# A change to a kernel

A Trainium2 kernel in raw Bass. Each change is traced through the code before it is run; then its result is given, and at the end why.

## The inputs

From the reference program:

~~~python
kernel_name = 'mk_gnn_preln_d1_gnn_r8_7d2c9c'
~~~

The reference program's inputs, by name, type and shape:

~~~text
x: float32 [6250, 128]
src: int32 [100000]
dst: int32 [100000]
edge_type_8: int32 [100000]
node_type_8: int32 [6250]
L0_gnn_Wk: float32 [2, 8, 128, 128]
L0_gnn_Wq: float32 [2, 8, 128, 128]
L0_gnn_Wv: float32 [2, 8, 128, 128]
L0_gnn_Wa: float32 [2, 8, 128, 128]
L0_gnn_pri: float32 [2, 8, 8]
L0_gnn_Watt: float32 [2, 8, 8, 16, 16]
L0_gnn_Wmsg: float32 [2, 8, 8, 16, 16]
L0_gnn_skip: float32 [2, 8]
L0_gnn_ln_g: float32 [2, 128]
L0_gnn_ln_b: float32 [2, 128]
L0_gnn_Wff: float32 [128, 128]
L0_gnn_bff: float32 [128]
~~~

## The kernel

This version passes the check below. Parts that the changes do not touch are left out, as marked.

~~~python
import concourse.bass as bass
from concourse import mybir
from contextlib import ExitStack
F32 = mybir.dt.float32
BF16 = mybir.dt.bfloat16
I32 = mybir.dt.int32
ALU = mybir.AluOpType
ACT = mybir.ActivationFunctionType
AX = mybir.AxisListType
P = 128
N = 6250
E = 100000
D = 128
H = 8
HS = D // H
TN = 8
R = 8
L = 2
NT = 50
NP = NT * P
G = 14
GH = G * H
B = 56
U = 4
T = B * G
EP = T * P
Q = 112
K7 = T // Q
W = K7 * P
NB = 16
BIG = 1e30
# ... lines 32 to 42 left out
def constants(nc, sb, sem):
    c = {}
    c["ident"] = sb("ident", [P, P])
    c["row"] = sb("row_iota", [P, P])
    c["before"] = sb("before", [P, P])
    c["ones"] = sb("ones", [P, P])
    c["tile_mask"] = sb("tile_mask", [GH, G])
    c["head_of_row"] = sb("head_of_row", [GH, H])
# ... lines 51 to 56 stand in the diff
        def _(pool):
# ... lines 58 to 64 stand in the diff
            g.affine_select(out=c["before"][:, :], in_=one[:, :], compare_op=ALU.is_ge, fill=0.0, base=-1,
                            pattern=[[1, P]], channel_multiplier=-1).then_inc(made, 1)
            g.affine_select(out=c["head_of_feature"][:, :], in_=one[0:H, :], compare_op=ALU.is_ge, fill=0.0,
# ... lines 68 to 81 stand in the diff
                                    c["ident"][0:GH, 0:GH].rearrange("p (g h) -> p h g", h=H),
                                    axis=AX.X, op=ALU.add).then_inc(copied, 1)
    return c
def edge_lists(nc, sem, dst, src, etype, edge_dst, edge_key, unsorted):
    full = E // W
    rest = E - full * W
    loaded, filled, keyed, stored, counted, summed = (sem(f"lists_{x}") for x in (
        "loaded", "filled", "keyed", "stored", "counted", "summed"))
    with ExitStack() as st:
        sb = lambda n, s, d=F32: st.enter_context(nc.sbuf_tensor(n, s, d))
# ... lines 92 to 94 left out
        ps = st.enter_context(nc.psum_tensor("l_ps", [1, 1], F32))
# ... lines 96 to 131 left out
def edge_sort(nc, c, sem, edge_dst, edge_key, unsorted, slots):
    s = Signals(sem, "sort")
    C1, C2 = 10, 6
    with ExitStack() as st:
        sb = lambda n, sh, d=F32: st.enter_context(nc.sbuf_tensor(f"s_{n}", sh, d))
        dst, key = sb("dst", [P, T], I32), sb("key", [P, T], I32)
        dstf, number = sb("dstf", [P, T]), sb("number", [P, T])
        after, diag, same = sb("after", [P, P]), sb("diag", [P, P]), sb("same", [P, P])
        zero, count, run = sb("zero", [P, NT]), sb("count", [P, NT]), sb("run", [P, NT])
        col, rank, total, held, place = (sb(n, [P, 1]) for n in ("col", "rank", "total", "held", "place"))
        idx, key_c, to, to1 = (sb(n, [P, 1], I32) for n in ("idx", "key_c", "to", "to1"))
        ps = st.enter_context(nc.psum_tensor("s_ps", [P, P], F32))
# ... lines 144 to 150 left out
        with nc.Block() as block:
# ... lines 152 to 168 left out
                    def then(ins, wait=True):
                        k[0] += 1
                        ins.then_inc(s["dv"], 1)
                        if wait:
                            dve.wait_ge(s["dv"], at + k[0])
# ... lines 174 to 178 left out
                    then(v.tensor_tensor(after[:, :], after[:, :], c["ident"][:, :], ALU.subtract))
# ... lines 180 to 186 left out
                        then(v.tensor_scalar(diag[:, :], c["ident"][:, :], col[:, 0:1], None, ALU.mult))
# ... lines 188 to 220 left out
                    nc.tensor.matmul(ps1[:, :], c["before"][:, :], run[:, NT - 1:NT], start=True, stop=True).then_inc(s["pe"], 1)
            @block.gpsimd
            def _(pool):
                g = nc.gpsimd
                at = lambda ap: bass.IndirectOffsetOnAxis(ap=ap[:, 0:1], axis=0)
                def ready():
                    pool.sem_inc(s["go"], 1)
                with where_unsorted(pool):
# ... lines 229 to 241 left out
                    with pool.Fori(0, T) as t:
# ... lines 243 to 247 left out
                        g.indirect_dma_start(out=edge_dst.rearrange("(e o) -> e o", o=1), out_offset=at(to1), in_=idx[:, :],
                                             in_offset=None).then_inc(s["put"], 16)
                        g.indirect_dma_start(out=edge_key.rearrange("(e o) -> e o", o=1), out_offset=at(to), in_=key_c[:, :],
                                             in_offset=None).then_inc(s["put"], 16)
                        pool.wait_ge(s["put"], (t * 2 + T + 2) * 16)
                        ready()
                    pool.wait_ge(s["put"], 16 * 3 * T)
                    ready()
def edge_tables(nc, c, sem, x, ntype, edge_dst, edge_key, tab, scratch):
    s = Signals(sem, "tables")
    with ExitStack() as st:
        sb = lambda n, sh, d=F32: st.enter_context(nc.sbuf_tensor(n, sh, d))
        cur, prev, key, lo_i, hi_i = (sb(f"e_{n}", [Q, W], I32) for n in ("cur", "prev", "key", "lo_i", "hi_i"))
        start, cid, rank, keyf, lo, hi = (sb(f"e_{n}", [Q, W]) for n in ("start", "cid", "rank", "keyf", "lo", "hi"))
        base, w0 = sb("e_base", [Q, 1]), sb("e_w0", [Q, K7])
        w0_i = sb("e_w0_i", [Q, K7], I32)
# ... lines 264 to 273 stand in the diff
        xr = sb("e_xr", [P, NT, XW])
        ps_t = [st.enter_context(nc.psum_tensor(f"e_ps_t{u}", [P, K7 + 1, P], F32)) for u in range(2)]
        ps_h = st.enter_context(nc.psum_tensor("e_ps_h", [P, NT], F32))
        ps_s = st.enter_context(nc.psum_tensor("e_ps_s", [P, 256], F32))
# ... lines 278 to 284 stand in the diff
                sp.dma_start(cur[:, :], edge_dst[1:EP + 1].rearrange("(p w) -> p w", w=W)).then_inc(s["loaded"], 16)
                sp.dma_start(prev[:, :], edge_dst[0:EP].rearrange("(p w) -> p w", w=W)).then_inc(s["loaded"], 16)
                sp.dma_start(key[:, :], edge_key.rearrange("(p w) -> p w", w=W)).then_inc(s["loaded"], 16)
# ... lines 288 to 294 left out
                w0_d = scratch["w0"].rearrange("(b s) -> b s", s=NB)
                with nc.allow_non_contiguous_dma(reason="a few words, once"):
                    sp.dma_start(w0_d[:, 0:K7], w0_i[0:Q:2, :]).then_inc(s["stored"], 16)
                    sp.dma_start(w0_d[:, K7:G], w0_i[1:Q:2, :]).then_inc(s["stored"], 16)
                    sp.dma_start(w0_d[:, G:NB], w0_i[0:Q:2, 0:NB - G]).then_inc(s["stored"], 16)
# ... lines 300 to 306 stand in the diff
                rank_d = scratch["rank"].rearrange("(b g o e) -> g o b e", g=G, e=P, o=1)
                for g in range(G):
                    sp.dma_start(lrb[g * H:(g + 1) * H, :, :], rank_d[g].to_broadcast([H, B, P])).then_inc(s["lrb_in"], 16)
                sp.wait_ge(s["rows_in"], 48)
            @block.vector
            def _(dve):
                v = nc.vector
                n = [0]
                def did(ins):
                    ins.then_inc(s["dv"], 1)
                    n[0] += 1
                def then(ins):
                    did(ins)
                    dve.wait_ge(s["dv"], n[0])
# ... lines 321 to 326 left out
                did(v.tensor_copy(hi[:, :], hi_i[:, :]))
                then(v.tensor_tensor_scan(cid[:, :], start[:, :], start[:, :], 0.0, ALU.add, ALU.max))
                dve.wait_ge(s["pe"], 1)
                then(v.tensor_scalar(cid[:, :], cid[:, :], ps_s[0:Q, 0:1], -1.0, ALU.add, ALU.add))
                c3 = cid[:, :].rearrange("p (k e) -> p k e", e=P)
                r3 = rank[:, :].rearrange("p (k e) -> p k e", e=P)
                s3 = start[:, :].rearrange("p (k e) -> p k e", e=P)
# ... lines 334 to 350 stand in the diff
                    v.tensor_tensor(hot_lo[u][:, :, :], row_b[:, :].rearrange("p (o e) -> p o e", o=1).to_broadcast([P, G, P]),
                                    lo_t[:, bass.ds(b * G, G)].rearrange("p (g o) -> p g o", o=1).to_broadcast([P, G, P]),
                                    ALU.is_equal).then_inc(s["hot"], 1)
                hots(0, 0, None)
                hots(1, 1, None)
                with dve.Fori(1, HALF) as i:
                    hots(i * 2, 0, i)
                    hots(i * 2 + 1, 1, i)
                dve.wait_ge(s["counted"], B + 1)
# ... lines 360 to 406 left out
            def _(act):
                def hots(b, u, i):
# ... lines 409 to 414 left out
                    nc.scalar.activation(hot_hi[u][:, :, :], off, ACT.Relu, bias=c["ones"][:, 0:1], scale=-1.0).then_inc(s["hot_hi"], 1)
                hots(0, 0, None)
                hots(1, 1, None)
                with act.Fori(1, HALF) as i:
# ... lines 419 to 421 left out
            def _(pool):
                g = nc.gpsimd
                g.memset(xr[:, :, :], 0.0).then_inc(s["filled"], 1)
# ... lines 425 to 430 stand in the diff
                        pool.wait_ge(s["hot_hi"], b - 1)
                    g.tensor_tensor(off_hi[u][:, :, :], row_b[:, 0:NT].rearrange("p (o e) -> p o e", o=1).to_broadcast([P, G, NT]),
                                    hi_t[:, bass.ds(b * G, G)].rearrange("p (g o) -> p g o", o=1).to_broadcast([P, G, NT]),
# ... lines 434 to 444 left out
def node_stage(nc, c, s, put_out, spent, l, tab, scratch, acc, weights, out):
    q_out, h_out = ([s[f"{x}_out{u}"] for u in range(2)] if l < L else None for x in "qh")
    first, last = l == 0, l == L
    PAIRS = NT // 2
    P2 = 2 * P
    HALF_R = R * 2 * HS
# ... lines 451 to 454 left out
    with ExitStack() as st:
        sb = lambda n, sh, d=F32: st.enter_context(nc.sbuf_tensor(f"n{l}_{n}", sh, d))
        pb = lambda n, sh: st.enter_context(nc.psum_tensor(f"n{l}_{n}", sh, F32))
# ... lines 458 to 474 left out
        ids = [sb(f"ids{u}", [P, 1], I32) for u in range(2)]
        ps_turn = pb("ps_turn", [P, 2, 256])
        if not last:
# ... lines 478 to 484 left out
            ps_kv, ps_q, ps_rel = pb("ps_kv", [P, 2, P2]), pb("ps_q", [P, 2, 256]), pb("ps_rel", [P, 4, 2, HALF_R])
# ... lines 486 to 490 left out
        def over(engine, step):
            start, stop = 1, PAIRS - 4
            for p in range(-LIN, start):
                step(p, p % 2, p // 2)
            with engine.Fori(0, (stop - start) // 2) as i:
                for n in range(2):
                    step(i * 2 + (start + n), (start + n) % 2, i + (start + n) // 2)
            for p in range(stop, PAIRS):
                step(p, p % 2, p // 2)
        def real(p):
            return not isinstance(p, int) or 0 <= p < PAIRS
        def early(p, n):
            return isinstance(p, int) and p < n
        def pair(a, p):
            return a[:, bass.ds(p * 2, 2), :]
# ... lines 506 to 514 left out
        with nc.Block() as block:
# ... lines 516 to 519 left out
                def did(ins):
                    ins.then_inc(s["dv"], 1)
                    n[0] += 1
                def then(ins):
                    did(ins)
                    dve.wait_ge(s["dv"], n[0])
# ... lines 526 to 572 left out
                    def then(ins, wait=True):
                        k[0] += 1
                        ins.then_inc(s["norm"], 1)
                        if wait:
                            dve.wait_ge(s["norm"], p * NORM + k[0])
# ... lines 578 to 660 left out
                    load(xr[:, :, :], tiles(scratch["rows"]), s["rows"])
# ... lines 662 to 728 left out
                def turned(p, u):
                    act.wait_ge(s["turn"], p + 1)
                    if not early(p, 2):
                        act.wait_ge(s["y_ps"], p * 2 - 2)
                    a.activation(ht[u][:, :, :], ps_turn[:, 0, :].rearrange("p (t n) -> p t n", t=2), ACT.Copy).then_inc(s["ht"], 1)
# ... lines 734 to 756 left out
            def _(pe):
# ... lines 758 to 771 left out
                def turn(p, u):
                    pe.wait_ge(s["norm"], (p + 1) * NORM)
                    if not early(p, 1):
                        pe.wait_ge(s["ht"], p)
                    for j in range(2):
                        ins = t_.transpose(ps_turn[:, 0, j * P:(j + 1) * P], final[u][:, j, :],
                                           c["ident"][:, :])
                    ins.then_inc(s["turn"], 1)
# ... lines 780 to 795 left out
                def related(p, j):
# ... lines 797 to 802 left out
                    for a in range(2):
                        for q in range(4):
                            rows = slice(q * 32, (q + 1) * 32)
                            ins = t_.matmul(ps_rel[:, q, a, :], kv_t[rows, a, j * P:(j + 1) * P],
# ... lines 807 to 839 left out
            def _(pool):
# ... lines 841 to 843 left out
                def put(i, u, peeled=False):
# ... lines 845 to 852 left out
                    pool.sem_inc(s["go"], 1)
                    if last:
                        g.indirect_dma_start(out=out[:, :], out_offset=bass.IndirectOffsetOnAxis(ap=ids[u][:, :], axis=0),
                                             in_=y[u][:, :], in_offset=None, bounds_check=N - 1, oob_is_err=False).then_inc(put_out[u], 16)
                    else:
                        g.indirect_dma_start(out=scratch["kv"].rearrange("(n r) d -> n (r d)", r=R),
                                             out_offset=bass.IndirectOffsetOnAxis(ap=ids[u][:, :], axis=0),
                                             in_=kv[u][:, :, :, :].rearrange("p r a d -> p (r a d)"), in_offset=None).then_inc(put_out[u], 16)
                put(0, 0, True)
                put(0, 1, True)
                with pool.Fori(1, NT // 2) as i:
                    for u in range(2):
                        put(i, u)
                for u in range(2):
# ... lines 867 to 885 stand in the diff
        carry = [sb(f"carry{u}", [H, G + 1]) for u in range(2)]
        into, top1, delta, grown = (sb(n, [H, G]) for n in ("into", "top1", "delta", "grown"))
# ... lines 888 to 894 stand in the diff
        for_dve, for_act = pb("ps_dve", [P, 512]), pb("ps_act", [P, 512])
        score_t, ends_ps, into_ps = for_dve[0:GH, 0:P], for_dve[0:H, 128:128 + 2 * G], for_dve[0:GH, 160:161]
        exp_ps, scale_ps = for_act[:, 0:GH], for_act[:, 128:128 + G]
        def over(engine, body, after, count=B):
            for j in range(U):
                body(0, j, j)
            with engine.Fori(1, count // U) as i:
                for j in range(U):
                    body(i, j, i * U + j)
            if after:
                after()
        def in_flight(i, j, b):
            whole = isinstance(b, int)
            return tuple(None if whole and not 0 <= b - n < B else (b - n, (j - n) % U) for n in range(3))
        def early(b, n):
            return isinstance(b, int) and b < n
        def windows(engine, regs, b, g):
# ... lines 912 to 922 stand in the diff
                        sp.wait_ge(s["spread"], (b - 1) * NF)
# ... lines 924 to 976 stand in the diff
                                 axis=AX.X).then_inc(s["score"], 1)
                def own_maxima(b):
                    dve.wait_ge(s["score_t"], b + 1)
                    dve.wait_ge(s["seam"], b + 1)
                    v.tensor_tensor_scan(fwd[:, :], seam[:, 0:P], score_t, -BIG, ALU.add, ALU.max).then_inc(s["chain"], 1)
                    dve.wait_ge(s["chain"], b * CHAIN + 1)
                    v.tensor_tensor_scan(top[:, ::-1], seam[:, 1:P + 1][:, ::-1], fwd[:, ::-1], -BIG, ALU.add, ALU.max).then_inc(s["chain"], 1)
                    dve.wait_ge(s["chain"], b * CHAIN + 2)
                    v.tensor_tensor(ends[:, :, :], c["tile_mask"][:, :].rearrange("p (o g) -> p o g", o=1).to_broadcast([GH, 2, G]),
# ... lines 986 to 993 stand in the diff
                    v.tensor_tensor_scan(ca[:, 1:G + 1], tab["pass"][:, bass.ds(b * G, G)], ends_ps[:, G:2 * G],
                                         cb[:, G:G + 1], ALU.add, ALU.max).then_inc(s["chain"], 1)
                    dve.wait_ge(s["chain"], b * CHAIN + 4)
                    v.tensor_tensor(into[:, :], ca[:, 0:G], tab["new"][:, bass.ds(b * G, G)], ALU.add).then_inc(s["chain"], 1)
                    dve.wait_ge(s["chain"], b * CHAIN + 5)
                    v.tensor_tensor(top1[:, :], into[:, :], ends_ps[:, 0:G], ALU.max).then_inc(s["chain"], 1)
                    v.tensor_tensor(into_x[:, :, :], into[:, :].rearrange("p (g o) -> p g o", o=1).to_broadcast([H, G, H]),
                                    c["ident"][0:H, 0:H].rearrange("p (o h) -> p o h", o=1).to_broadcast([H, G, H]),
                                    ALU.mult).then_inc(s["carry"], 1)
                    dve.wait_ge(s["chain"], b * CHAIN + 6)
                    v.tensor_tensor(delta[:, :], into[:, :], top1[:, :], ALU.subtract).then_inc(s["scale"], 1)
                def shift(b):
                    dve.wait_ge(s["carry_ps"], b + 1)
                    v.tensor_tensor_scan(m[:, :], seam[:, 0:P], top[:, :], into_ps, ALU.add, ALU.max).then_inc(s["chain"], 1)
                    dve.wait_ge(s["chain"], b * CHAIN + 7)
# ... lines 1009 to 1043 stand in the diff
                over(dve, step, end, B - U)
                dve.wait_ge(s["column"], T)
            @block.scalar
# ... lines 1047 to 1071 stand in the diff
                    a.activation(seam[:, :], tab["seam"][:, bass.ds(b, 1), :].rearrange("p o e -> p (o e)"),
# ... lines 1073 to 1104 stand in the diff
                over(act, step, end)
# ... lines 1106 to 1177 stand in the diff
                over(pe, step, end)
CHAIN = 7
def gnn(nc: bass.Bass, x, src, dst, edge_type_8, node_type_8, Wk, Wq, Wv, Wa, pri, Watt, Wmsg, skip, ln_g, ln_b,
        Wff, bff, out):
    weights = dict(Wk=Wk, Wq=Wq, Wv=Wv, Wa=Wa, pri=pri, Watt=Watt, Wmsg=Wmsg, skip=skip, ln_g=ln_g, ln_b=ln_b,
# ... lines 1183 to 1196 stand in the diff
        tab["pass"] = sb("tile_pass_sb", [H, T], BF16)
        unsorted = sb("unsorted", [1, 1], I32)
        edge_lists(nc, sem, dst, src, edge_type_8, edge_dst, edge_key, unsorted)
        edge_sort(nc, c, sem, edge_dst, edge_key, unsorted, dram("dst_slots", [NP, 1]))
        edge_tables(nc, c, sem, x, node_type_8, edge_dst, edge_key, tab, scratch)
        acc = sb("acc", [P, 2, NP])
# ... lines 1203 to 1224 left out
~~~

## The check

Each version is built for the chip and then run in the instruction-level simulator with its race detector on. The run must end, and the outputs must be finite and agree with the reference within bounds. A version can fail by a data race, a semaphore race, a deadlock, NaN or inf, wrong values, a read of memory that it has not written, or a refusal by the build. The simulator fills memory that was never written with NaN and refuses most reads of bytes that still belong to an earlier tile.

## Change 1, to the kernel above

~~~diff
--- before.py
+++ after.py
@@ -51,6 +51,7 @@
     c["head_of_feature"] = sb("head_of_feature", [H, D])
     c["type_iota"] = sb("type_iota", [P, TN])
     c["type_iota_i"] = sb("type_iota_i", [P, P], I32)
+    c["number_i"], c["number"] = sb("number_i", [P, 1], I32), sb("number", [P, 1])
     made, copied = sem("constants_made"), sem("constants_copied")
     with nc.Block() as block:
         @block.gpsimd
@@ -58,7 +59,8 @@
             g = nc.gpsimd
             g.memset(c["ones"][:, :], 1.0).then_inc(made, 1)
             g.iota(c["type_iota_i"][:, :], [[1, P]], base=0, channel_multiplier=0).then_inc(made, 1)
-            pool.wait_ge(made, 2)
+            g.iota(c["number_i"][:, :], [[0, 1]], base=0, channel_multiplier=1).then_inc(made, 1)
+            pool.wait_ge(made, 3)
             one = c["ones"]
             g.affine_select(out=c["ident"][:, :], in_=one[:, :], compare_op=ALU.is_equal, fill=0.0, base=0,
                             pattern=[[1, P]], channel_multiplier=-1).then_inc(made, 1)
@@ -68,14 +70,15 @@
                             base=0, pattern=[[1, D]], channel_multiplier=-HS).then_inc(made, 1)
             g.affine_select(out=c["tile_mask"][:, :], in_=one[0:GH, 0:G], compare_op=ALU.is_ge, fill=0.0,
                             base=0, pattern=[[-H, G]], channel_multiplier=1).then_inc(made, 1)
-            pool.wait_ge(made, 6)
+            pool.wait_ge(made, 7)
             g.affine_select(out=c["head_of_feature"][:, :], in_=c["head_of_feature"][:, :], compare_op=ALU.is_ge,
                             fill=0.0, base=HS - 1, pattern=[[-1, D]], channel_multiplier=HS).then_inc(made, 1)
             g.affine_select(out=c["tile_mask"][:, :], in_=c["tile_mask"][:, :], compare_op=ALU.is_ge,
                             fill=0.0, base=H - 1, pattern=[[H, G]], channel_multiplier=-1).then_inc(made, 1)
         @block.vector
         def _(dve):
-            dve.wait_ge(made, 8)
+            dve.wait_ge(made, 9)
+            nc.vector.tensor_copy(c["number"][:, :], c["number_i"][:, :]).then_inc(copied, 1)
             nc.vector.tensor_copy(c["row"][:, :], c["type_iota_i"][:, :]).then_inc(copied, 1)
             nc.vector.tensor_copy(c["type_iota"][:, :], c["type_iota_i"][:, 0:TN]).then_inc(copied, 1)
             nc.vector.tensor_reduce(c["head_of_row"][:, :],
@@ -264,10 +267,12 @@
         new_f, pas_f = sb("e_new", [Q, K7], BF16), sb("e_pas", [Q, K7], BF16)
         lo_t, hi_t = sb("e_lo_t", [P, T], BF16), sb("e_hi_t", [P, T], BF16)
         row_b = sb("e_row_b", [P, P], BF16)
+        rank_b = sb("e_rank_b", [Q, W], BF16)
         hot_lo = [sb(f"e_hot_lo{u}", [P, G, P], BF16) for u in range(2)]
         hot_hi = [sb(f"e_hot_hi{u}", [P, G, NT], BF16) for u in range(2)]
         off_hi = [sb(f"e_off_hi{u}", [P, G, NT], BF16) for u in range(2)]
         zero_b = sb("e_zero_b", [P, P], BF16)
+        zero_rank = sb("e_zero_rank", [P, G], BF16)
         has, pre, tot, run, num, cf = (sb(f"e_{n}", [P, NT]) for n in ("has", "pre", "tot", "run", "num", "cf"))
         nt_i, n_i, compact = sb("e_nt_i", [P, NT], I32), sb("e_n_i", [P, NT], I32), sb("e_compact", [P, NT], I32)
         lrb = sb("e_lrb", [GH, B, P])
@@ -278,7 +283,7 @@
         full = N // P
         rest = N - full * P
         HALF = B // 2
-        tiles_of = lambda a: a[:, :].rearrange("p (q k) -> p k q", k=K7)
+        tiles_of = lambda a: a.rearrange("p (q k) -> p k q", k=K7)
         with nc.Block() as block:
             @block.sync
             def _(sp):
@@ -300,7 +305,11 @@
                 sp.dma_start(scratch["rank"].rearrange("(p w) -> p w", w=W), rank[:, :]).then_inc(s["stored"], 16)
                 sp.dma_start(scratch["new"].rearrange("(p w) -> p w", w=K7), new_f[:, :]).then_inc(s["stored"], 16)
                 sp.dma_start(scratch["pas"].rearrange("(p w) -> p w", w=K7), pas_f[:, :]).then_inc(s["stored"], 16)
-                sp.wait_ge(s["stored"], 96)
+                sp.wait_ge(s["rank16"], 1)
+                sp.wait_ge(s["pads"], 2)
+                sp.dma_start(scratch["rank16"][0:EP].rearrange("(p w) -> p w", w=W), rank_b[:, :]).then_inc(s["stored"], 16)
+                sp.dma_start(scratch["rank16"][EP:EP + G * P].rearrange("(p w) -> p w", w=G), zero_rank[:, :]).then_inc(s["stored"], 16)
+                sp.wait_ge(s["stored"], 128)
                 sp.dma_start(tab["w0"][:, :], scratch["w0"].rearrange("(p w) -> p w", p=1)).then_inc(s["rows_in"], 16)
                 for to, of in ((tab["new"], scratch["new"]), (tab["pass"], scratch["pas"])):
                     sp.dma_start(to[:, :], of.rearrange("(p w) -> p w", p=1).to_broadcast([H, T])).then_inc(s["rows_in"], 16)
@@ -334,17 +343,18 @@
                 did(v.tensor_copy(w0_i[:, :], c3[:, :, 0]))
                 then(v.tensor_tensor(r3, c3, c3[:, :, 0:1].to_broadcast([Q, K7, P]), ALU.subtract))
                 then(v.tensor_scalar(new_f[:, :], s3[:, :, 0], -BIG, None, ALU.mult))
+                v.tensor_copy(rank_b[:, :], rank[:, :]).then_inc(s["rank16"], 1)
                 did(v.scalar_tensor_tensor(out=pas_f[:, :], in0=r3[:, :, P - 1], scalar=-BIG, in1=new_f[:, :],
                                            op0=ALU.mult, op1=ALU.add))
                 then(v.tensor_copy(row_b[:, :], c["row"][:, :]))
                 dve.wait_ge(s["pe"], 2)
-                did(v.tensor_copy(tiles_of(tab["rank"]), ps_t[0][:, 0:K7, 0:Q]))
+                did(v.tensor_copy(tiles_of(tab["rank"][:, :]), ps_t[0][:, 0:K7, 0:Q]))
                 dve.wait_ge(s["pe"], 3)
-                did(v.tensor_copy(tiles_of(tab["key"]), ps_t[1][:, 0:K7, 0:Q]))
+                did(v.tensor_copy(tiles_of(tab["key"][:, 0:T]), ps_t[1][:, 0:K7, 0:Q]))
                 dve.wait_ge(s["pe"], 4)
-                did(v.tensor_copy(tiles_of(lo_t), ps_t[0][:, 0:K7, 0:Q]))
+                did(v.tensor_copy(tiles_of(lo_t[:, :]), ps_t[0][:, 0:K7, 0:Q]))
                 dve.wait_ge(s["pe"], 5)
-                then(v.tensor_copy(tiles_of(hi_t), ps_t[1][:, 0:K7, 0:Q]))
+                then(v.tensor_copy(tiles_of(hi_t[:, :]), ps_t[1][:, 0:K7, 0:Q]))
                 def hots(b, u, i):
                     if i is not None:
                         dve.wait_ge(s["counted"], b - 1)
@@ -425,6 +435,8 @@
                 g.memset(nt_i[:, :], 0).then_inc(s["filled"], 1)
                 g.memset(zero_b[:, :], 0.0).then_inc(s["filled"], 1)
                 g.iota(n_i[:, :], [[P, NT]], base=0, channel_multiplier=1).then_inc(s["filled"], 1)
+                g.memset(zero_rank[:, :], 0.0).then_inc(s["pads"], 1)
+                g.memset(tab["key"][:, T:T + U * G], 0).then_inc(s["pads"], 1)
                 pool.wait_ge(s["dv"], 17)
                 def offsets(b, u, i):
                     if i is not None:
@@ -867,19 +879,22 @@
                     pool.wait_ge(put_out[u], 8 * NT)
 def edge_stage(nc, c, s, rows_in, spent, l, tab, scratch, acc):
     q_in = [s[f"q_in{u}"] for u in range(2)]
+    ranks_in = [s[f"ranks_in{u}"] for u in range(2)]
     TP = G // 2
     EARLY = 8
     FOUR = 4
     NF = -(-G // FOUR)
+    AHEAD = 2 * U
     fours = [range(FOUR * k, min(G, FOUR * (k + 1))) for k in range(NF)]
     with ExitStack() as st:
         sb = lambda n, sh, d=F32: st.enter_context(nc.sbuf_tensor(f"g{l}_{n}", sh, d))
         pb = lambda n, sh: st.enter_context(nc.psum_tensor(f"g{l}_{n}", sh, F32))
-        ids = [sb(f"ids{j}", [P, G], I32) for j in range(U)]
+        ids = [sb(f"ids{u}", [P, U * G], I32) for u in range(2)]
         rows = [sb(f"rows{j}", [P, G, 2 * D]) for j in range(U)]
         qw = [sb(f"qw{u}", [P, G, D]) for u in range(2)]
+        rank_row = [sb(f"rank_row{u}", [P, G * P], BF16) for u in range(2)]
+        hot_t = [sb(f"hot_t{u}", [P, G, P]) for u in range(2)]
         hot = [sb(f"hot{j}", [P, G, P]) for j in range(U)]
-        hot_t = sb("hot_t", [P, G, P])
         score = sb("score", [P, G, H])
         fwd, top, m, shifted, exp_t = (sb(n, [GH, P]) for n in ("fwd", "top", "m", "shifted", "exp_t"))
         ends = sb("ends", [GH, 2, G])
@@ -888,7 +903,6 @@
         into_x = sb("into_x", [H, G, H])
         seam = sb("seam", [GH, P + 1], BF16)
         scale = [sb(f"scale{u}", [P, G]) for u in range(2)]
-        firsts = [sb(f"firsts{u}", [P, G, 2]) for u in range(2)]
         ps_q = [pb(f"ps_q{u}", [P, FOUR, D]) for u in range(2)]
         ps_hot = [pb(f"ps_hot{u}", [P, FOUR, P]) for u in range(2)]
         ps_sum = [pb(f"ps_sum{u}", [P, 2, 2, P]) for u in range(2)]
@@ -912,11 +926,16 @@
             if g % 4 == 0:
                 engine.reg_load(regs, tab["w0"][0:1, bass.ds(b * NB + g, 4)])
             return engine.snap(regs[g % 4], min_val=0, max_val=N)
+        def pair(k):
+            return range(2 * k, 2 * k + 2)
         with nc.Block() as block:
             @block.sync
             def _(sp):
                 spent.clear(sp)
                 regs = [sp.alloc_register(f"sp_window{l}_{k}") for k in range(4)]
+                rank_d = scratch["rank16"].rearrange("(b o w) -> b o w", o=1, w=G * P)
+                def ranks(b, u):
+                    sp.dma_start(rank_row[u][:, :], rank_d[bass.ds(b, 1), :, :].rearrange("b o w -> (b o) w").to_broadcast([P, G * P])).then_inc(ranks_in[u], 16)
                 def batch(i, j, b):
                     u = j % 2
                     if not early(b, 2):
@@ -924,53 +943,65 @@
                     for g in range(G):
                         w = windows(sp, regs, b, g)
                         sp.dma_start(qw[u][:, g, :], scratch["q"][bass.ds(w, P), :]).then_inc(q_in[u], 16)
+                    if not early(b, 1):
+                        sp.wait_ge(s["hot_t"], b)
+                    ranks(b + 1, 1 - u)
+                ranks(0, 0)
                 over(sp, batch, None)
+                sp.wait_ge(ranks_in[0], (B // 2 + 1) * 16)
             @block.gpsimd
             def _(pool):
                 g_ = nc.gpsimd
-                def batch(i, j, b):
-                    if not early(b, U):
-                        pool.wait_ge(s["sums"], (b - U + 1) * TP)
-                    g_.tensor_copy(ids[j][:, :], tab["key"][:, bass.ds(b * G, G)]).then_inc(s["ids"], 1)
-                    pool.wait_ge(s["ids"], b + 1)
-                    pool.sem_inc(s["go"], 1)
+                def number(first, u):
+                    g_.tensor_copy(ids[u][:, :], tab["key"][:, bass.ds(first * G, U * G)]).then_inc(s["ids"], 1)
+                def batch(b, j, half, turn):
                     for g in range(G):
+                        if g % FOUR == 0 and not early(b, U):
+                            pool.wait_ge(s["sums"], (b - U) * TP + min(TP, g // 2 + 2))
+                            pool.sem_inc(s["go"], 1)
+                        if g == EARLY and j == U - 1:
+                            number(b + 1, 1 - half)
+                        if g == 0 and j == 0:
+                            pool.wait_ge(s["ids"], turn + 1)
+                            pool.sem_inc(s["go"], 1)
                         g_.indirect_dma_start(out=rows[j][:, g, :], out_offset=None, in_=scratch["kv"][:, :],
-                                              in_offset=bass.IndirectOffsetOnAxis(ap=ids[j][:, g:g + 1], axis=0)).then_inc(rows_in[2 * j + (g >= EARLY)], 16)
-                    if isinstance(b, int) and b == 0:
-                        g_.memset(acc[:, :, :], 0.0).then_inc(s["zeroed"], 1)
-                        for u in range(2):
-                            g_.memset(carry[u][:, :], -BIG).then_inc(s["zeroed"], 1)
-                over(pool, batch, None)
+                                              in_offset=bass.IndirectOffsetOnAxis(ap=ids[half][:, j * G + g:j * G + g + 1], axis=0)).then_inc(rows_in[2 * j + (g >= EARLY)], 16)
+                def eight(first, turn):
+                    for n in range(AHEAD):
+                        batch(first + n, n % U, n // U, turn + n // U)
+                number(0, 0)
+                eight(0, 0)
+                with pool.Fori(1, B // AHEAD) as i:
+                    eight(i * AHEAD, i * 2)
             @block.vector
             def _(dve):
                 v = nc.vector
                 regs = [dve.alloc_register(f"dve_window{l}_{k}") for k in range(4)]
-                def one_hot(b, j):
-                    if not early(b, U):
-                        dve.wait_ge(s["sums"], (b - U + 1) * TP)
-                    v.tensor_tensor(hot[j][:, :, :], c["row"][:, :].rearrange("p (o e) -> p o e", o=1).to_broadcast([P, G, P]),
-                                    tab["rank"][:, bass.ds(b * G, G)].rearrange("p (g o) -> p g o", o=1).to_broadcast([P, G, P]),
-                                    ALU.is_equal).then_inc(s["hot"], 1)
-                def columns(b, j, some):
-                    dve.wait_ge(s["copied"], b * G + some[-1] + 1)
-                    for g in some:
-                        w = windows(dve, regs, b, g)
+                def one_hot(b, u, turn):
+                    dve.wait_ge(ranks_in[u], turn * 16)
+                    if not early(b, 2):
+                        dve.wait_ge(s["spread"], (b - 1) * NF)
+                        dve.wait_ge(s["turned_ps"], (b - 1) * NF)
+                    v.tensor_scalar(hot_t[u][:, :, :].rearrange("p g e -> p (g e)"), rank_row[u][:, :], c["number"][:, 0:1], None,
+                                    ALU.is_equal).then_inc(s["hot_t"], 1)
+                def columns(b, j, k):
+                    at_node = [windows(dve, regs, b, g) for g in pair(k)]
+                    dve.wait_ge(s["copied"], b * G + 2 * k + 2)
+                    for g, w in zip(pair(k), at_node):
                         if not (early(b, 1) and g == 0):
                             dve.wait_ge(s["column"], b * G + g)
                         at = acc[:, :, bass.ds(w, 1)]
-                        v.scalar_tensor_tensor(out=at, in0=at, scalar=scale[j % 2][:, g:g + 1], in1=firsts[j % 2][:, g, :].rearrange("p (a o) -> p a o", o=1),
+                        v.scalar_tensor_tensor(out=at, in0=at, scalar=scale[j % 2][:, g:g + 1], in1=ps_sum[(j * TP + k) % 2][:, g % 2, :, 0:1],
                                                op0=ALU.mult, op1=ALU.add).then_inc(s["column"], 1)
-                def products(i, j, b, some):
-                    for k in some:
-                        four = fours[k]
-                        if k == 0:
-                            dve.wait_ge(rows_in[2 * j], (i + 1) * 16 * EARLY)
-                        if k * FOUR == EARLY:
-                            dve.wait_ge(rows_in[2 * j + 1], (i + 1) * 16 * (G - EARLY))
-                        part = rows[j][:, four[0]:four[-1] + 1, 0:D]
-                        dve.wait_ge(s["spread"], b * NF + k + 1)
-                        v.tensor_tensor(part, part, ps_q[k % 2][:, 0:len(four), :], ALU.mult).then_inc(s["prod"], 1)
+                def products(i, j, b, k):
+                    four = fours[k]
+                    if k == 0:
+                        dve.wait_ge(rows_in[2 * j], (i + 1) * 16 * EARLY)
+                    if k * FOUR == EARLY:
+                        dve.wait_ge(rows_in[2 * j + 1], (i + 1) * 16 * (G - EARLY))
+                    part = rows[j][:, four[0]:four[-1] + 1, 0:D]
+                    dve.wait_ge(s["spread"], b * NF + k + 1)
+                    v.tensor_tensor(part, part, ps_q[k % 2][:, 0:len(four), :], ALU.mult).then_inc(s["prod"], 1)
                 def scores(j, b):
                     dve.wait_ge(s["prod"], b * NF + NF)
                     v.reduce_sum(score[:, :, :], rows[j][:, :, 0:D].rearrange("p g (h d) -> p g h d", h=H),
@@ -986,8 +1017,6 @@
                                     top[:, 0:P:P - 1].rearrange("p (a o) -> p a o", o=1).to_broadcast([GH, 2, G]),
                                     ALU.mult).then_inc(s["ends"], 1)
                 def carried(b, j):
-                    if early(b, 1):
-                        dve.wait_ge(s["zeroed"], 3)
                     dve.wait_ge(s["ends_ps"], b + 1)
                     ca, cb = carry[j % 2], carry[1 - j % 2]
                     v.tensor_copy(ca[:, 0:1], cb[:, G:G + 1]).then_inc(s["chain"], 1)
@@ -1009,35 +1038,51 @@
                     v.tensor_tensor(shifted[:, :], score_t, m[:, :], ALU.subtract).then_inc(s["shifted"], 1)
                 def messages(b, j):
                     dve.wait_ge(s["exp_sb"], b + 1)
-                    v.tensor_tensor(rows[j][:, :, D:2 * D], rows[j][:, :, D:2 * D], rows[j][:, :, 0:D], ALU.mult).then_inc(s["message"], 1)
+                    part = rows[j][:, :, D:2 * D].rearrange("p g (h d) -> p g h d", h=H)
+                    v.tensor_tensor(part, part, exp_ps.rearrange("p (g h o) -> p g h o", h=H, o=1).to_broadcast([P, G, H, HS]),
+                                    ALU.mult).then_inc(s["message"], 1)
                 def step(i, j, b):
                     new, mid, old = in_flight(i, j, b)
                     if mid:
                         own_maxima(mid[0])
-                    if new:
-                        products(i, j, b, [0])
+                    if old:
+                        columns(*old, 0)
+                    if new:
+                        products(i, j, b, 0)
                     if mid:
                         carried(*mid)
+                    if old:
+                        columns(*old, 1)
                     if new and in_flight(i, j + 1, b + 1)[0]:
-                        one_hot(b + 1, (j + 1) % U)
+                        one_hot(b + 1, (j + 1) % 2, i * 2 + (j + 1) // 2 + 1)
                     if mid:
                         shift(mid[0])
-                    if new:
-                        products(i, j, b, [1])
-                    if old:
-                        columns(*old, range(0, 4))
-                    if new:
-                        products(i, j, b, [2])
-                    if old:
-                        columns(*old, range(4, 8))
-                    if new:
-                        products(i, j, b, [3])
+                    if old:
+                        columns(*old, 2)
+                    if new:
+                        products(i, j, b, 1)
+                    if old:
+                        columns(*old, 3)
+                    if new:
+                        products(i, j, b, 2)
+                    if old:
+                        columns(*old, 4)
+                    if new:
+                        products(i, j, b, 3)
+                    if old:
+                        columns(*old, 5)
+                    if new:
                         scores(j, b)
                     if mid:
                         messages(*mid)
                     if old:
-                        columns(*old, range(8, G))
-                one_hot(0, 0)
+                        columns(*old, 6)
+                v.memset(acc[:, 0, :], 0.0).then_inc(s["zeroed"], 1)
+                v.memset(acc[:, 1, :], 0.0).then_inc(s["zeroed"], 1)
+                for u in range(2):
+                    v.memset(carry[u][:, :], -BIG).then_inc(s["zeroed"], 1)
+                one_hot(0, 0, 1)
+                dve.wait_ge(s["zeroed"], 4)
                 def end():
                     for n in range(U + 2):
                         step(B // U - 1, n, B - U + n)
@@ -1047,25 +1092,21 @@
             def _(act):
                 a = nc.scalar
                 regs = [act.alloc_register(f"act_window{l}_{k}") for k in range(4)]
-                def copies(b, j, some):
-                    for g in some:
+                def copies(b, j, k):
+                    for g in pair(k):
                         w = windows(act, regs, b, g)
-                        ps = ps_sum[(j * TP + g // 2) % 2]
                         if g % 2 == 0:
-                            act.wait_ge(s["sums"], b * TP + g // 2 + 1)
-                            a.activation(firsts[j % 2][:, g:g + 2, :].rearrange("p g (a o) -> p g a o", o=1),
-                                         ps[:, :, :, 0:1], ACT.Copy)
+                            act.wait_ge(s["sums"], b * TP + k + 1)
                         if early(b, 1) and g == 0:
-                            act.wait_ge(s["zeroed"], 3)
+                            act.wait_ge(s["zeroed"], 4)
                         else:
                             act.wait_ge(s["copied"], b * G + g)
-                        a.activation(acc[:, :, bass.ds(w + 1, P - 1)], ps[:, g % 2, :, 1:P],
+                        a.activation(acc[:, :, bass.ds(w + 1, P - 1)], ps_sum[(j * TP + k) % 2][:, g % 2, :, 1:P],
                                      ACT.Copy).then_inc(s["copied"], 1)
-                def turned(b, some):
-                    for k in some:
-                        four = fours[k]
-                        act.wait_ge(s["turned_ps"], b * NF + k + 1)
-                        a.activation(hot_t[:, four[0]:four[-1] + 1, :], ps_hot[k % 2][:, 0:len(four), :], ACT.Copy).then_inc(s["turned"], 1)
+                def turned(b, j, k):
+                    four = fours[k]
+                    act.wait_ge(s["turned_ps"], b * NF + k + 1)
+                    a.activation(hot[j][:, four[0]:four[-1] + 1, :], ps_hot[k % 2][:, 0:len(four), :], ACT.Copy).then_inc(s["turned"], 1)
                 def flags(b):
                     if not early(b, 1):
                         act.wait_ge(s["chain"], b * CHAIN)
@@ -1073,32 +1114,41 @@
                                  ACT.Copy).then_inc(s["seam"], 1)
                 def step(i, j, b):
                     new, mid, old = in_flight(i, j, b)
-                    if new:
-                        turned(b, range(0, 3))
-                    if old:
-                        copies(*old, range(0, 4))
+                    if old:
+                        copies(*old, 0)
+                    if new:
+                        turned(b, j, 0)
+                    if old:
+                        copies(*old, 1)
                     if mid:
                         act.wait_ge(s["scale"], mid[0] + 1)
                         a.activation(grown[:, :], delta[:, :], ACT.Exp).then_inc(s["scale_sb"], 1)
-                    if new:
-                        turned(b, [3])
-                    if old:
-                        copies(*old, range(4, 8))
+                    if old:
+                        copies(*old, 2)
                     if mid:
                         act.wait_ge(s["scale_ps"], mid[0] + 1)
                         a.activation(scale[mid[1] % 2][:, :], scale_ps, ACT.Copy).then_inc(s["scale_sb"], 1)
                         act.wait_ge(s["shifted"], mid[0] + 1)
                         a.activation(exp_t[:, :], shifted[:, :], ACT.Exp).then_inc(s["exp_t"], 1)
-                    if old:
-                        copies(*old, range(8, 10))
+                    if new:
+                        turned(b, j, 1)
+                    if old:
+                        copies(*old, 3)
                     if mid:
                         act.wait_ge(s["exp_ps"], mid[0] + 1)
                         a.activation(rows[mid[1]][:, :, 0:D].rearrange("p g (h d) -> p g h d", h=H),
                                      exp_ps.rearrange("p (g h o) -> p g h o", h=H, o=1).to_broadcast([P, G, H, HS]), ACT.Copy).then_inc(s["exp_sb"], 1)
                     if old:
-                        copies(*old, range(10, G))
+                        copies(*old, 4)
+                    if new:
+                        turned(b, j, 2)
+                        turned(b, j, 3)
+                    if old:
+                        copies(*old, 5)
                     if new:
                         flags(b)
+                    if old:
+                        copies(*old, 6)
                 def end():
                     for n in range(2):
                         step(B // U, n, B + n)
@@ -1106,72 +1156,75 @@
             @block.tensor
             def _(pe):
                 t = nc.tensor
-                def sums(b, j, some):
-                    for g in some:
-                        if g == 0:
-                            pe.wait_ge(s["message"], b + 1)
-                        if g % 2 == 0 and not (early(b, 1) and g < 4):
-                            pe.wait_ge(s["copied"], b * G + g - 2)
-                        ps = ps_sum[(j * TP + g // 2) % 2]
+                def sums(b, j, k):
+                    if k == 0:
+                        pe.wait_ge(s["message"], b + 1)
+                        pe.wait_ge(s["turned"], (b + 1) * NF)
+                    if not (early(b, 1) and k < 2):
+                        pe.wait_ge(s["column"], b * G + 2 * k - 2)
+                    ps = ps_sum[(j * TP + k) % 2]
+                    for g in pair(k):
                         t.matmul(ps[:, g % 2, 0, :], rows[j][:, g, D:2 * D], hot[j][:, g, :], start=True, stop=True)
                         ins = t.matmul(ps[:, g % 2, 1, :], rows[j][:, g, 0:D], hot[j][:, g, :], start=True, stop=True)
-                        if g % 2:
-                            ins.then_inc(s["sums"], 1)
-                def turn(b, j, some):
-                    for k in some:
-                        if k == 0:
-                            pe.wait_ge(s["hot"], b + 1)
-                        if not (early(b, 1) and k < 2):
-                            pe.wait_ge(s["turned"], b * NF + k - 1)
-                        for n, g in enumerate(fours[k]):
-                            ins = t.transpose(ps_hot[k % 2][:, n, :], hot[j][:, g, :], c["ident"][:, :])
-                        ins.then_inc(s["turned_ps"], 1)
-                def spread(i, j, b, some):
-                    for k in some:
-                        if k == 0:
-                            pe.wait_ge(q_in[j % 2], (i * 2 + j // 2 + 1) * 16 * G)
-                        pe.wait_ge(s["turned"], b * NF + k + 1)
-                        if not (early(b, 1) and k < 2):
-                            pe.wait_ge(s["prod"], b * NF + k - 1)
-                        for n, g in enumerate(fours[k]):
-                            ins = t.matmul(ps_q[k % 2][:, n, :], hot_t[:, g, :], qw[j % 2][:, g, :], start=True, stop=True)
-                        ins.then_inc(s["spread"], 1)
+                    ins.then_inc(s["sums"], 1)
+                def turn(b, j, k):
+                    if not (early(b, 1) and k < 2):
+                        pe.wait_ge(s["turned"], b * NF + k - 1)
+                    for n, g in enumerate(fours[k]):
+                        ins = t.transpose(ps_hot[k % 2][:, n, :], hot_t[j % 2][:, g, :], c["ident"][:, :])
+                    ins.then_inc(s["turned_ps"], 1)
+                def spread(i, j, b, k):
+                    if k == 0:
+                        pe.wait_ge(q_in[j % 2], (i * 2 + j // 2 + 1) * 16 * G)
+                        pe.wait_ge(s["hot_t"], b + 1)
+                    if not (early(b, 1) and k < 2):
+                        pe.wait_ge(s["prod"], b * NF + k - 1)
+                    for n, g in enumerate(fours[k]):
+                        ins = t.matmul(ps_q[k % 2][:, n, :], hot_t[j % 2][:, g, :], qw[j % 2][:, g, :], start=True, stop=True)
+                    ins.then_inc(s["spread"], 1)
                 def step(i, j, b):
                     new, mid, old = in_flight(i, j, b)
-                    if new:
-                        turn(b, j, [0, 1])
                     if mid:
                         pe.wait_ge(s["score"], mid[0] + 1)
                         t.transpose(score_t, score[:, :, :].rearrange("p g h -> p (g h)"), c["ident"][:, :]).then_inc(s["score_t"], 1)
                     if new:
-                        spread(i, j, b, [0])
-                        turn(b, j, [2])
-                    if old:
-                        sums(*old, range(0, 4))
+                        spread(i, j, b, 0)
+                    if old:
+                        sums(*old, 0)
+                    if new:
+                        turn(b, j, 0)
                     if mid:
                         pe.wait_ge(s["ends"], mid[0] + 1)
                         t.matmul(ends_ps, c["head_of_row"][:, :], ends[:, :, :].rearrange("p a g -> p (a g)"), start=True, stop=True).then_inc(s["ends_ps"], 1)
-                    if new:
-                        turn(b, j, [3])
-                        spread(i, j, b, [1])
-                    if old:
-                        sums(*old, range(4, 8))
+                    if old:
+                        sums(*old, 1)
+                    if new:
+                        spread(i, j, b, 1)
                     if mid:
                         pe.wait_ge(s["carry"], mid[0] + 1)
                         t.matmul(into_ps, into_x[:, :, :].rearrange("p g h -> p (g h)"), c["ones"][0:H, 0:1], start=True, stop=True).then_inc(s["carry_ps"], 1)
                         pe.wait_ge(s["scale_sb"], mid[0] * 2 + 1)
                         t.matmul(scale_ps, c["head_of_feature"][:, :], grown[:, :], start=True, stop=True).then_inc(s["scale_ps"], 1)
-                    if new:
-                        spread(i, j, b, [2])
-                    if old:
-                        sums(*old, range(8, 10))
-                    if new:
-                        spread(i, j, b, [3])
+                    if old:
+                        sums(*old, 2)
+                    if new:
+                        turn(b, j, 1)
+                        spread(i, j, b, 2)
+                    if old:
+                        sums(*old, 3)
                     if mid:
                         pe.wait_ge(s["exp_t"], mid[0] + 1)
                         t.transpose(exp_ps, exp_t[:, :], c["ident"][0:GH, 0:GH]).then_inc(s["exp_ps"], 1)
-                    if old:
-                        sums(*old, range(10, G))
+                    if new:
+                        turn(b, j, 2)
+                        spread(i, j, b, 3)
+                    if old:
+                        sums(*old, 4)
+                    if new:
+                        turn(b, j, 3)
+                    if old:
+                        sums(*old, 5)
+                        sums(*old, 6)
                 def end():
                     for n in range(2):
                         step(B // U, n, B + n)
@@ -1183,14 +1236,14 @@
                    Wff=Wff, bff=bff)
     dram = lambda n, sh, d=F32: nc.dram_tensor(n, sh, d, kind="Internal").ap()
     edge_dst, edge_key = dram("edge_dst", [EP + 1], I32), dram("edge_key", [EP], I32)
-    scratch = dict(w0=dram("window_starts", [B * NB], I32), rank=dram("edge_rank", [EP]), new=dram("tile_new", [T], BF16),
+    scratch = dict(w0=dram("window_starts", [B * NB], I32), rank=dram("edge_rank", [EP]), rank16=dram("edge_rank16", [EP + G * P], BF16), new=dram("tile_new", [T], BF16),
                    pas=dram("tile_pass", [T], BF16), type=dram("node_type_row", [NP], BF16), rows=dram("node_rows", [NP, XW]), h=dram("node_h", [NP, D]),
                    q=dram("node_q", [NP, D]), kv=dram("node_kv", [NP * R, 2 * D]))
     with ExitStack() as st:
         sb = lambda n, s, d=F32: st.enter_context(nc.sbuf_tensor(n, s, d))
         sem = lambda n: st.enter_context(nc.semaphore(n))
         c = constants(nc, sb, sem)
-        tab = dict(key=sb("edge_key_sb", [P, T], I32), rank=sb("edge_rank_sb", [P, T]),
+        tab = dict(key=sb("edge_key_sb", [P, T + U * G], I32), rank=sb("edge_rank_sb", [P, T]),
                    seam=sb("seam_flags", [GH, B, P + 1], BF16),
                    w0=sb("window_starts_sb", [1, B * NB], I32), new=sb("tile_new_sb", [H, T], BF16),
                    id=sb("node_id", [P, NT], I32), type=sb("node_type", [P, NT, TN]))
~~~

### Trace

1. Diff inventory.
- `constants`: adds `number_i` and `number`. The `made` waits move 2→3, 6→7, 8→9, and there is one more `copied` increment.
- `edge_tables`: adds `rank_b`, `zero_rank`, semaphores `rank16` and `pads`, two stores to `scratch["rank16"]`, and `stored` 96→128. `tiles_of` now takes views, and the `key` pad columns are cleared.
- `edge_stage` buffers: `ids` becomes two of [P,56]. `rank_row` is new, `hot_t` is doubled, `firsts` is gone.
- SP streams rank rows. Pool gathers with finer waits. DVE builds `hot_t`, reads `ps_sum` and `exp_ps` directly, and zeroes `acc`.
- ACT fills `hot[j]`. PE transposes `hot_t` and waits on `column`. The step orders are rewritten.
- `gnn`: DRAM `edge_rank16`, `key` widened to T+56.

2. Do the constants counts hold? One memset and two iotas give `made` 3. Ident, before, head_of_feature and tile_mask bring it to 7, and two more selects to 9. DVE then waits for 9, so `number_i` is complete before its copy.

3. Is `rank_b` ready and exact? `rank` comes from the `r3` op, which is a `then` and so is waited for. Ranks lie in 0..127, exact in bf16. The copy increments `rank16` and not `dv`, so `pool.wait_ge(s["dv"], 17)` keeps its count. SP waits `rank16` ≥ 1 and `pads` ≥ 2, then stores. Three w0 stores, three old ones and two new ones make 8·16 = 128. The sizes are 112·896 = 100352 = EP and 128·14 = 1792. Rows of 1792 give 57 in all, so `ranks(56)` stays inside and reads written zeros. Pool's pad write (columns 784..839) is disjoint from DVE's `0:T`.

4. Space, in bytes per partition, in the edge stage.
- Constants: 3200.
- Tables: 3360+3136+14448+3584+1568+200+1600+1568+4 = 29468.
- `acc`: 51200.
- Stage: ids 448, rows 57344, qw 14336, rank_row 7168, hot_t 14336, hot 28672, score 448, five scan tiles 2560, small ones 1274, making 126586.

The total is 210454 against about 208 KiB, leaving about 2,400. Rounding the 54 tensors up to 32 bytes costs at most about 1,730. It fits unless the omitted lines 1203–1224 hold something persistent; those cannot be read. PSUM stays at 2+2+2+1+1 = 8 banks.

5. Rank row reuse. Batch b loads `ranks(b+1, 1-u)` after `hot_t` ≥ b, meaning one_hot(b-1), the last reader of that buffer, is done. Batch 0 writes buffer 1, still unused. DVE's turn for batch b+1 is `i * 2 + (j + 1) // 2 + 1`: batch 1 gives 1, batch 2 gives 2, batch 53 (i=13, j=0) gives 27 = 53//2+1. Could two transfers share one semaphore in flight? `ranks(b+3)` waits for one_hot(b+1), which already consumed `ranks(b+1)`. The Trainium skill's DMA page warns about that sharing; here it does not arise. Buffer 0 receives 28+1 loads, matching the last SP wait.

6. Is the one-hot right? `hot_t[node, g, e]` is rank of e equal to the partition number. Spread contracts over nodes with `qw`; the transpose gives `hot[edge, node]` for the sums. Input bf16, scalar fp32 [P,1], output fp32: legal. Overwriting `hot_t[u]` at b waits `spread` and `turned_ps` ≥ (b-1)·4, so both readers of batch b-2 have finished.

7. `hot[j]` rewritten by ACT for batch b: are sums(b-4) complete? ACT waited `sums` ≥ (b-3)·7 for copies(b-4, 6), two steps earlier. PE reads after `turned` ≥ (b+1)·4.

8. Gather reuse in Pool: for g=0,4,8,12 the wait adds 2,4,6,7 pairs, covering tiles 0–3, 4–7, 8–11, 12–13. For `ids`: at b=7, g=8, `number(8, 0)` overwrites ids[0]. Might gathers 12 and 13 of batch 3 still be reading it? Pool has seen sums of batch 3. Those need message(3), which follows products waiting for all 8 and all 6 gathers of that batch, so every reader is finished. The `ids` wait is 1, 2, then 2i+1, 2i+2, matching the copies issued. The last call reads columns 784..839, the written pad.

9. `ps_sum` bank sharing. ACT copies both tiles of pair k; DVE waits `copied` ≥ bG+2k+2, then reads column 0; PE refills after `column` ≥ bG+2k-2, the end of pair k-2. For b=4, k=0 it is 54, the end of batch 3's pair 5, which used that bank (parity 0+0 against 21+5). No two engines meet there. On `acc`, ACT writes from w+1 up and later windows do not go back, so each column keeps its meaning.

10. `messages` now reads `exp_ps` in the `for_act` bank. The PSUM page makes even ACT and DVE reads of one bank collide. DVE waits `exp_sb` ≥ b+1, the completion of ACT's read. Next access: PE's scale matmul of step n+1, which follows sums(old, 0) waiting `message` ≥ b+1. ACT's `scale_ps` read waits for that matmul. The bank is ordered. The operands, one PSUM and one SBUF with shape [P,14,8,16], are legal.

11. `acc` and `carry` zeroing: four DVE increments, DVE itself waits 4, ACT waits 4 before its first copy.

12. Deadlock, generic step n with m=n-1, o=n-2.
- PE spread(n,0) needs one_hot(n) from DVE step n-1. sums(o,0) needs message from step n-1 and column oG-2. sums(o,1) needs column oG, the last of DVE step n-1.
- carry needs DVE columns(o,0), fed by sums(o,0) and copies(o,0), then products(n,0), fed by spread(n,0).
- Grown needs ACT turned(n,0), already fed by turn(n,0), and copies(o,1).
- `shifted` needs one_hot(n+1): spread and turned_ps of n-1, all past, and SP batch n.
- spread(n,3) needs products(n,1), after columns(o,2), fed by sums(o,2). turn(n,3) needs turned(n,1), fed by turn(n,1). sums(o,6) needs columns(o,4), fed by products(n,2), spread(n,2) and copies(o,4).

No cycle appears. In step 0 mid and old are absent; at b=55 `in_flight` gives None for 56, so no extra one-hot is made.

13. Window registers: `pair(k)` reads regs 0–1 or 2–3 after the load at g=0,4,8,12. Both snaps precede the use, and no other DVE or ACT routine reloads them. `scale[j % 2]` is rewritten only after a carry two batches on, which follows all old columns.

14. Weighing. No printed line leaves an access unordered, a count short or a value altered. The riskiest new access is DVE's read of `exp_ps`, closed by `dve.wait_ge(s["exp_sb"], b + 1)` before it and by PE's `message` wait after. The residual risks are the thin margin of about 2,400 bytes and the unseen semaphore handling. The forecast is that this version will pass.

Verdict before the run: it passes the check (chance of passing: 82 in 100).

### Result

The version passed the check. It also gave the right result on a Trainium2 chip.

## Why change 1 passed

A near version failed with a data race:

~~~text
RaceCondition: Single-core race (core 0)
WRITE(n1_bd0) without proper synchronization with prior op WRITE(g0_rank_row0) that updates edges_ranks_in0 to 464, but this WRITE only waited on edges_ranks_in0 >= 448. The prior op is SDMA packets on HWDGE queue of SP (qSPDynamicHW) engines 0,1,2,3,4,5,6,7,8,9,10,11,12,13,14,15 (#962 on engine 0).
[cut]
~~~

From that version to this one:

~~~diff
--- before.py
+++ after.py
@@ -949,4 +949,5 @@
                 ranks(0, 0)
                 over(sp, batch, None)
+                sp.wait_ge(ranks_in[0], (B // 2 + 1) * 16)
             @block.gpsimd
             def _(pool):
~~~

The fragile place is the prefetch that nothing consumes. Each SP batch ends with `ranks(b + 1, 1 - u)`, so batch 55 loads row 56 into `rank_row[0]`. Buffer 0 gets the initial load plus 28 from the odd batches: 29 loads, 29·16 = 464.

DVE's last wait on that semaphore is for batch 54, turn 28, or 448. No one-hot is built for batch 56, so no DVE wait covers the last transfer.

`sp.wait_ge(ranks_in[0], (B // 2 + 1) * 16)` waits for exactly 464 before SP leaves the block. Buffer 1 serves the odd batches 1 to 55, 28 loads, all consumed.

The near version differs only by lacking that line. Its message gives the same pair of numbers: `g0_rank_row0` updates `edges_ranks_in0` to 464, while the later write of `n1_bd0` waited only for 448. Likely the next node stage places `n1_bd0` on the bytes that `g0_rank_row0` released; the allocation is not printed.

The deciding rule is in the message, and the Trainium skill's DMA page agrees: data has landed only once the full semaphore increment has arrived. The near version was not run on a chip.

The trace in hindsight. The forecast was right. Step 5 decided the fragile point: it counted "28+1 loads, matching the last SP wait", which is 464. It did not say what the wait protects, namely the next stage's reuse of the released SBUF bytes, and step 14 ranked the `exp_ps` read as the riskiest access instead. Step 4's space total recounts to 210454 bytes of about 208 KiB but rested on left-out lines 1203 to 1224; the build settles that it fits. The simulator pass settles the doubt about semaphore handling for the simulator; the chip run shows a right result there.

To carry over. When a change adds a one-ahead DMA prefetch into a scoped buffer, count the loads per semaphore against the last consumer's wait, and check that something waits for the unconsumed final load before the buffer's memory is released.
